# Final merge pass moved from a two-slot to a three-slot ring of smaller chunks, and edge keys copied and broadcast earlier in each batch step

A Trainium2 kernel in raw Bass, reviewed for correctness before it was run.

## The reference

~~~python
import numpy as np
import jax
import jax.numpy as jnp
def _softmax(x, axis=-1):
    return jax.nn.softmax(x, axis=axis)
def _gelu(x):
    return jax.nn.gelu(x, approximate=True)
def _silu(x):
    return jax.nn.silu(x)
def _sigmoid(x):
    return jax.nn.sigmoid(x)
def _layernorm(x, axis=-1, eps=1e-05):
    m = jnp.mean(x, axis=axis, keepdims=True)
    v = jnp.var(x, axis=axis, keepdims=True)
    return (x - m) / jnp.sqrt(v + eps)
def _scatter_add(tgt, idx, src, axis=0):
    return tgt.at[idx].add(src)
def _segment_sum(src, seg, n):
    return jax.ops.segment_sum(src, seg, n)
kernel_name = 'mk_gnn_preln_d2_gnn_r32_1da0a9'
def setup_inputs(seed: int=0):
    np.random.seed(seed)
    _w = jnp.asarray
    def _rec_inputs():
        import jax
        import jax.numpy as jnp
        _gk = jax.random.key(seed)
        x = -0.000202 + 1 * jax.random.normal(jax.random.fold_in(_gk, 1), (50000, 64), jnp.float32)
        src = jax.random.randint(jax.random.fold_in(_gk, 2), (50000,), 0, 50000, jnp.int32)
        dst = jnp.minimum((50000 * jax.random.uniform(jax.random.fold_in(_gk, 3), (50000,)) ** 2.0).astype(jnp.int32), 49999)
        _o = jnp.argsort(dst, stable=True)
        src = src[_o]
        dst = dst[_o]
        return (x, src, dst)
    x, src, dst = _rec_inputs()
    def _L0_gnn_setup():
        import jax, jax.numpy as jnp
        import numpy as np
        N_NODES = 3125
        N_EDGES = 1250000
        D_IN = 64
        D_OUT = 64
        key = jax.random.key(seed)
        k1, k2, k3, k4, k5 = jax.random.split(key, 5)
        x = jax.random.normal(k1, (N_NODES, D_IN), dtype=jnp.float32)
        edge_index = jax.random.randint(k2, (2, N_EDGES), 0, N_NODES, dtype=jnp.int64)
        w_neigh = jax.random.normal(k3, (D_OUT, D_IN), dtype=jnp.float32) / np.sqrt(D_IN)
        w_self = jax.random.normal(k4, (D_OUT, D_IN), dtype=jnp.float32) / np.sqrt(D_IN)
        b_self = jax.random.normal(k5, (D_OUT,), dtype=jnp.float32) * 0.01
        return {'x': x, 'edge_index': edge_index, 'w_neigh': w_neigh, 'w_self': w_self, 'b_self': b_self}
    _L0_gnn_all = _L0_gnn_setup()
    _L0_gnn_in = {k: v for k, v in _L0_gnn_all.items() if k in ('w_neigh', 'w_self', 'b_self')}
    del _L0_gnn_all
    def _L1_gnn_setup():
        import jax, jax.numpy as jnp
        import numpy as np
        N, E, D = (50000, 25000, 64)
        key = jax.random.key(seed)
        ks = jax.random.split(key, 8)
        s = 1.0 / np.sqrt(2 * D)
        inp = {'node_emb': jax.random.normal(ks[0], (N, D), dtype=jnp.float32), 'edge_index': jax.random.randint(ks[1], (2, E), 0, N, dtype=jnp.int64), 'W1': jax.random.normal(ks[2], (2 * D, D), dtype=jnp.float32) * s, 'b1': jnp.zeros((D,), dtype=jnp.float32), 'W2': jax.random.normal(ks[3], (D, D), dtype=jnp.float32) * (1.0 / np.sqrt(D)), 'b2': jnp.zeros((D,), dtype=jnp.float32), 'Wg': jax.random.normal(ks[4], (D, D), dtype=jnp.float32) * (1.0 / np.sqrt(D)), 'bg': jnp.zeros((D,), dtype=jnp.float32)}
        return inp
    _L1_gnn_all = _L1_gnn_setup()
    _L1_gnn_in = {k: v for k, v in _L1_gnn_all.items() if k in ('W1', 'b1', 'W2', 'b2', 'Wg', 'bg')}
    del _L1_gnn_all
    return {'x': x, 'src': src, 'dst': dst, 'L0_gnn_w_neigh': _L0_gnn_in['w_neigh'], 'L0_gnn_w_self': _L0_gnn_in['w_self'], 'L0_gnn_b_self': _L0_gnn_in['b_self'], 'L1_gnn_W1': _L1_gnn_in['W1'], 'L1_gnn_b1': _L1_gnn_in['b1'], 'L1_gnn_W2': _L1_gnn_in['W2'], 'L1_gnn_b2': _L1_gnn_in['b2'], 'L1_gnn_Wg': _L1_gnn_in['Wg'], 'L1_gnn_bg': _L1_gnn_in['bg']}
def reference(x, src, dst, L0_gnn_w_neigh, L0_gnn_w_self, L0_gnn_b_self, L1_gnn_W1, L1_gnn_b1, L1_gnn_W2, L1_gnn_b2, L1_gnn_Wg, L1_gnn_bg):
    import jax
    import jax.numpy as jnp
    def _L0_gnn_ref(x, edge_index, w_neigh, w_self, b_self):
        import jax, jax.numpy as jnp
        import numpy as np
        N_NODES = 3125
        N_EDGES = 1250000
        D_IN = 64
        D_OUT = 64
        num_nodes = x.shape[0]
        src, dst = (edge_index[0], edge_index[1])
        agg = jax.ops.segment_sum(x[src], dst, num_segments=num_nodes)
        degree = jax.ops.segment_sum(jnp.ones_like(dst, dtype=x.dtype), dst, num_segments=num_nodes)
        degree = jnp.maximum(degree, 1.0)
        agg = agg / degree[:, None]
        return agg @ w_neigh.T + x @ w_self.T + b_self
    def _L1_gnn_ref(node_emb, edge_index, W1, b1, W2, b2, Wg, bg):
        import jax, jax.numpy as jnp
        import numpy as np
        src, dst = (edge_index[0], edge_index[1])
        pair_emb = jnp.concatenate([node_emb[src], node_emb[dst]], axis=-1)
        h = jax.nn.relu(pair_emb @ W1 + b1)
        interaction = h @ W2 + b2
        gate = jax.nn.sigmoid(interaction @ Wg + bg)
        gated = interaction * gate
        N = node_emb.shape[0]
        summed = jax.ops.segment_sum(gated, src, num_segments=N)
        counts = jax.ops.segment_sum(jnp.ones((src.shape[0],), dtype=gated.dtype), src, num_segments=N)
        pooled = summed / jnp.maximum(counts, 1.0)[:, None]
        return pooled
    edge_index = jnp.stack([src, dst])
    h = jnp.maximum(_layernorm(x, axis=-1), 0.0)
    x = x + _L0_gnn_ref(h, edge_index, L0_gnn_w_neigh, L0_gnn_w_self, L0_gnn_b_self)
    h = jnp.maximum(_layernorm(x, axis=-1), 0.0)
    x = x + _L1_gnn_ref(h, edge_index, L1_gnn_W1, L1_gnn_b1, L1_gnn_W2, L1_gnn_b2, L1_gnn_Wg, L1_gnn_bg)
    return x
_drawn_inputs = setup_inputs
def setup_inputs(seed=0):
    import zlib
    import numpy as np
    out = dict(_drawn_inputs(seed))
    spreads = {'L1_gnn_b1': (0.0, 0.433), 'L1_gnn_b2': (0.0, 0.1), 'L1_gnn_bg': (0.0, 0.8)}
    factors = {'L0_gnn_b_self': 7.755}
    for name, (base, spread) in spreads.items():
        noise = np.random.default_rng([zlib.crc32(name.encode()), seed]).standard_normal(out[name].shape)
        drawn = base * np.exp(spread * noise) if base else spread * noise
        out[name] = jnp.asarray(drawn.astype(out[name].dtype))
    for name, factor in factors.items():
        out[name] = (out[name] * factor).astype(out[name].dtype)
    return out
~~~

## The kernel before

This version passed the check below.

~~~python
from collections import namedtuple
from contextlib import ExitStack
import numpy as np
import concourse.bass as bass
from concourse import mybir
F32 = mybir.dt.float32
I32 = mybir.dt.int32
ALU = mybir.AluOpType
ACT = mybir.ActivationFunctionType
AX = mybir.AxisListType
N = 50000
D = 64
P = 128
COLS = N // P
TAIL = N - P * COLS
BT = 5
RING = 3
TRIPS = COLS // (RING * BT)
BATCHES = RING * TRIPS + 1
ROW = D + 1
PEELED = 2
ZERO_ROWS = 392
ZERO_DMAS = 14
LATE_ROWS = 414
LATE_DMAS = TRIPS - 1 - PEELED
CHUNK = 39
CHUNKS = COLS // CHUNK
LEAD = 1
EPS = 1e-5
Batch = namedtuple("Batch", "layer trip u g parts tiles")
def batch(layer, trip, u):
    return Batch(layer, trip, u, layer * BATCHES + RING * trip + u, P, BT)
def tail(layer):
    return Batch(layer, TRIPS, 0, layer * BATCHES + RING * TRIPS, TAIL, 1)
def before(b, back=1):
    if isinstance(b.trip, int) and RING * b.trip + b.u < back:
        return None
    at = b.u - back
    return batch(b.layer, b.trip + at // RING, at % RING)
def after(b, ahead):
    at = b.u + ahead
    if isinstance(b.trip, int) and RING * b.trip + at >= RING * TRIPS:
        return tail(b.layer) if RING * b.trip + at == RING * TRIPS else None
    return batch(b.layer, b.trip + at // RING, at % RING)
def slot_free(b):
    return b.g if b.layer and isinstance(b.trip, int) and b.trip == 0 and b.u == 0 else b.g - RING + 1
def gathered_by(b):
    earlier = (TRIPS * BT + (b.u == 0)) * b.layer
    return 16 * (earlier + (1 + b.layer) * (b.trip * BT + b.tiles))
def scatters(trip, tiles, table):
    while tiles < 0:
        trip, tiles = trip - 1, tiles + RING * BT
    return trip * ((RING * BT + 1 - table) // 2) + (tiles + 1 - table) // 2
def until(engine, semaphore, value):
    if isinstance(value, int) and value <= 0:
        return
    engine.wait_ge(semaphore, value)
def every_batch(engine, layer, step):
    for trip in range(PEELED):
        for u in range(RING):
            step(batch(layer, trip, u))
    with engine.Fori(PEELED, TRIPS - 1) as trip:
        for u in range(RING):
            step(batch(layer, trip, u))
    for u in range(RING):
        step(batch(layer, TRIPS - 1, u))
    step(tail(layer))
def every_chunk(engine, step):
    for s in range(2):
        step(0, s)
    with engine.Fori(1, CHUNKS // 2) as pair:
        for s in range(2):
            step(pair, s)
def build(nc, x, src, dst, w_neigh, w_self, b_self, W1, b1, W2, b2, Wg, bg, out):
    ctx = ExitStack()
    with ctx:
        def sb(name, shape, dt=F32):
            return ctx.enter_context(nc.sbuf_tensor(name, shape, dt))
        def sem(name):
            return ctx.enter_context(nc.semaphore(name))
        def dram(name, shape):
            return nc.dram_tensor(name, shape, F32, kind="Internal").ap()
        tables = [[dram("sums_in_a", [ZERO_ROWS * P, ROW]), dram("sums_in_b", [ZERO_ROWS * P, ROW])],
                  [dram("sums_out_a", [LATE_ROWS * P, ROW]), dram("sums_out_b", [LATE_ROWS * P, ROW])]]
        x1 = dram("x1", [N, D])
        xs = sb("xs", [P, COLS, D])
        xs_tail = sb("xs_tail", [TAIL, D])
        edges = sb("edges", [P, 2, COLS], I32)
        edges_tail = sb("edges_tail", [TAIL, 2, 1], I32)
        take = sb("take", [P, RING, 2, BT], I32)
        rows = sb("rows", [P, RING, BT, 2, D])
        xc = sb("xc", [P, RING, BT, 2, D])
        sq = sb("sq", [P, BT, 2, D])
        row_sum = sb("row_sum", [P, 2 * BT])
        neg_mean = sb("neg_mean", [P, 2 * BT])
        sq_sum = sb("sq_sum", [P, 2 * BT])
        var = sb("var", [P, 2 * BT])
        half_bits = sb("half_bits", [P, 2 * BT], I32)
        guess = sb("guess", [P, 4, 2 * BT])
        y2 = sb("y2", [P, 2 * BT])
        vy2 = sb("vy2", [P, 2 * BT])
        hT = sb("hT", [P, BT * P])
        aT = sb("aT", [D + 1, BT * P])
        gate = sb("gate", [P, BT, D])
        msg = sb("msg", [P, BT, ROW])
        key = sb("key", [P, RING, BT])
        later = sb("later", [P, RING, BT, P])
        rank = sb("rank", [P, RING, BT])
        to_spare = sb("to_spare", [P, BT])
        shift = sb("shift", [P, BT])
        put = sb("put", [P, RING, BT], I32)
        summed = sb("summed", [P, RING, BT, ROW])
        chunk_a = sb("chunk_a", [P, 2, CHUNK, ROW])
        chunk_b = sb("chunk_b", [P, 2, CHUNK, ROW])
        count = sb("count", [P, CHUNK])
        count1 = sb("count1", [P, CHUNK])
        per_count = sb("per_count", [P, CHUNK])
        zeros = sb("zeros", [P, ZERO_ROWS * ROW // ZERO_DMAS])
        ident = sb("ident", [P, P])
        lower = sb("lower", [P, P])
        spare_i = sb("spare_i", [P, 1], I32)
        spare = sb("spare", [P, 1])
        ones_row = sb("ones_row", [1, P])
        pick_last = sb("pick_last", [1, D + 1])
        w_in = sb("w_in", [P, P])
        w_in_T = sb("w_in_T", [P, P])
        b_in = sb("b_in", [1, D])
        w1 = sb("w1", [P, D])
        b1_col = sb("b1_col", [D, 1])
        w2 = sb("w2", [D + 1, D])
        w2T = sb("w2T", [D, D + 1])
        wg = sb("wg", [D, D])
        bg_row = sb("bg_row", [1, D])
        w2g = sb("w2g", [D + 1, 2 * D])
        ps_key = ctx.enter_context(nc.psum_tensor("ps_key", [P, 1024], F32))
        ps_T = ctx.enter_context(nc.psum_tensor("ps_T", [P, 1024], F32))
        ps_a = ps_T
        ps_out = ctx.enter_context(nc.psum_tensor("ps_out", [P, 1024], F32))
        ps_sums = ctx.enter_context(nc.psum_tensor("ps_sums", [P, 512], F32))
        ps_sum = ps_sums[:, 0:BT * ROW].rearrange("p (t f) -> p t f", f=ROW)
        proj = ps_out[:, 0:BT * P].rearrange("p (t f) -> p t f", f=P)
        loaded_edges = sem("loaded_edges")
        loaded_weights = sem("loaded_weights")
        built = sem("built")
        cleared_w_in = sem("cleared_w_in")
        zeros_ready = sem("zeros_ready")
        constants = sem("constants")
        spare_ready = sem("spare_ready")
        weights_T = sem("weights_T")
        w_copied = sem("w_copied")
        w2g_done = sem("w2g_done")
        w2g_ready = sem("w2g_ready")
        cleared = [[sem(f"cleared{ly}{k}") for k in range(2)] for ly in range(2)]
        keys_ready = sem("keys_ready")
        key_spread = sem("key_spread")
        take_ready = sem("take_ready")
        gathered = [sem(f"gathered{u}") for u in range(RING)]
        nodes_loaded = [sem(f"nodes_loaded{u}") for u in range(RING)]
        summed_rows = sem("summed_rows")
        mean_ready = sem("mean_ready")
        centred = sem("centred")
        squared = sem("squared")
        sq_summed = sem("sq_summed")
        newton = sem("newton")
        normed = sem("normed")
        transposed = sem("transposed")
        hT_ready = sem("hT_ready")
        hidden = sem("hidden")
        aT_ready = sem("aT_ready")
        projected = sem("projected")
        self_added = sem("self_added")
        gate_ready = sem("gate_ready")
        msg_ready = sem("msg_ready")
        later_ready = sem("later_ready")
        spare_step = sem("spare_step")
        put_ready = sem("put_ready")
        combined = sem("combined")
        summed_ready = sem("summed_ready")
        scattered = [[sem(f"scattered{ly}{k}") for k in range(2)] for ly in range(2)]
        pool_passed = sem("pool_passed")
        chunk_loaded = [sem(f"chunk_loaded{s}") for s in range(2)]
        chunk_step = sem("chunk_step")
        chunk_ready = sem("chunk_ready")
        stored_x1 = sem("stored_x1")
        stored_out = sem("stored_out")
        block = ctx.enter_context(nc.Block())
        def node_cols(a, c0, n):
            return a[0:P * COLS, :].rearrange("(p c) f -> p c f", p=P)[:, bass.ds(c0, n), :]
        @block.sync
        def _(sp):
            for w, e in enumerate((src, dst)):
                sp.dma_start(edges[:, w, :], e[0:P * COLS].rearrange("(p c) -> p c", p=P)).then_inc(loaded_edges, 16)
                sp.dma_start(edges_tail[:, w, :], e[P * COLS:N].unsqueeze(1)).then_inc(loaded_edges, 16)
            def load_nodes(b):
                until(sp, centred, slot_free(b))
                if b.tiles == BT:
                    cols = node_cols(x, (b.trip * RING + b.u) * BT, BT)
                    sp.dma_start(rows[:, b.u, :, 1, :], cols).then_inc(nodes_loaded[b.u], 16)
                    sp.dma_start(xs[:, bass.ds((b.trip * RING + b.u) * BT, BT), :], cols).then_inc(nodes_loaded[b.u], 16)
                else:
                    sp.dma_start(rows[0:TAIL, b.u, 0, 1, :], x[P * COLS:N, :]).then_inc(nodes_loaded[b.u], 16)
                    sp.dma_start(xs_tail[:, :], x[P * COLS:N, :]).then_inc(nodes_loaded[b.u], 16)
                if not isinstance(b.trip, int) and b.u == 1:
                    w = LATE_ROWS * ROW // LATE_DMAS
                    for k in range(2):
                        piece = tables[1][k].rearrange("(p c) f -> p (c f)", p=P)[:, bass.ds((b.trip - PEELED) * w, w)]
                        sp.dma_start(piece, zeros[:, 0:w]).then_inc(cleared[1][k], 16)
            every_batch(sp, 0, load_nodes)
            for layer in range(2):
                for k in range(2):
                    sp.wait_ge(scattered[layer][k], 16 * scatters(TRIPS, 1, k))
                def load_chunk(pair, s):
                    done = layer * (CHUNKS + 1) + 2 * pair + s
                    until(sp, chunk_ready, done if layer and isinstance(pair, int) and s == 0 else done - 1)
                    for k, chunk in enumerate((chunk_a, chunk_b)):
                        sp.dma_start(chunk[:, s, :, :], node_cols(tables[layer][k], pair * 2 * CHUNK + s * CHUNK, CHUNK))\
                          .then_inc(chunk_loaded[s], 16)
                every_chunk(sp, load_chunk)
                sp.wait_ge(chunk_ready, layer * (CHUNKS + 1) + CHUNKS - 1)
                for k, chunk in enumerate((chunk_a, chunk_b)):
                    sp.dma_start(chunk[0:TAIL, 0, 0, :], tables[layer][k][P * COLS:N, :]).then_inc(chunk_loaded[0], 16)
            sp.wait_ge(stored_out, 16 * (CHUNKS + 1))
        @block.gpsimd
        def _(pool):
            pool.memset(ident[:, :], 0.0).then_inc(built, 1)
            pool.memset(lower[:, :], 1.0).then_inc(built, 1)
            pool.wait_ge(built, 2)
            pool.affine_select(out=ident[:, :], in_=ident[:, :], compare_op=ALU.not_equal, fill=1.0,
                               base=0, pattern=[[-1, P]], channel_multiplier=1).then_inc(built, 1)
            pool.affine_select(out=lower[:, :], in_=lower[:, :], compare_op=ALU.is_ge, fill=0.0,
                               base=0, pattern=[[-1, P]], channel_multiplier=1).then_inc(built, 1)
            pool.iota(spare_i[:, :], pattern=[[0, 1]], base=N, channel_multiplier=1).then_inc(built, 1)
            last_node = pool.to_reg(N - 1)
            last_row = pool.to_reg(N + P - 1)
            def gather(b, t, w):
                pool.indirect_dma_start(
                    rows[0:b.parts, b.u, t, w, :], None, (x1 if b.layer else x)[:, :],
                    bass.IndirectOffsetOnAxis(ap=take[0:b.parts, b.u, w, t:t + 1], axis=0),
                    bounds_check=last_node, oob_is_err=True, compute_op=ALU.bypass).then_inc(gathered[b.u], 16)
            def scatter(b, t):
                k = (b.u * BT + t) % 2
                done = scattered[b.layer][k]
                if isinstance(b.trip, int) and (RING * b.trip + b.u) * BT + t < 2:
                    pool.wait_ge(cleared[b.layer][k], 16 * (LATE_DMAS if b.layer else ZERO_DMAS))
                else:
                    pool.wait_ge(done, 16 * scatters(b.trip, b.u * BT + t, k))
                pool.sem_inc(pool_passed, 1)
                pool.indirect_dma_start(
                    tables[b.layer][k][:, :],
                    bass.IndirectOffsetOnAxis(ap=put[0:b.parts, b.u, t:t + 1], axis=0),
                    summed[0:b.parts, b.u, t, :], None,
                    bounds_check=last_row, oob_is_err=True, compute_op=ALU.add).then_inc(done, 16)
            def scatter_ready(b):
                pool.wait_ge(put_ready, b.g + 1)
                pool.wait_ge(summed_ready, b.g + 1)
                pool.sem_inc(pool_passed, 1)
            def step(b):
                pool.wait_ge(take_ready, b.g + 1)
                until(pool, centred, slot_free(b))
                pool.sem_inc(pool_passed, 1)
                old = before(b, RING)
                for t in range(BT + LEAD):
                    if t < b.tiles:
                        for w in range(1 + b.layer):
                            gather(b, t, w)
                    if old and t >= LEAD:
                        if t == LEAD:
                            scatter_ready(old)
                        scatter(old, t - LEAD)
            for layer in range(2):
                if layer:
                    pool.wait_ge(stored_x1, 16 * (CHUNKS + 1))
                    pool.sem_inc(pool_passed, 1)
                every_batch(pool, layer, step)
                for b in (batch(layer, TRIPS - 1, 1), batch(layer, TRIPS - 1, 2), tail(layer)):
                    scatter_ready(b)
                    for t in range(b.tiles):
                        scatter(b, t)
        @block.vector
        def _(dve):
            nc.vector.memset(zeros[:, :], 0.0).then_inc(zeros_ready, 1)
            nc.vector.memset(w_in[:, :], 0.0).then_inc(cleared_w_in, 1)
            nc.vector.memset(ones_row[:, :], 1.0).then_inc(constants, 1)
            nc.vector.memset(pick_last[:, :], 0.0).then_inc(constants, 1)
            nc.vector.memset(aT[:, :], 1.0).then_inc(constants, 1)
            nc.vector.memset(msg[:, :, :], 1.0).then_inc(constants, 1)
            dve.wait_ge(constants, 2)
            nc.vector.memset(pick_last[:, D:D + 1], 1.0).then_inc(constants, 1)
            dve.wait_ge(built, 5)
            nc.vector.tensor_copy(spare[:, :], spare_i[:, :]).then_inc(spare_ready, 1)
            dve.wait_ge(loaded_edges, 64)
            def copy_indices(b):
                if b.tiles == BT:
                    nc.vector.tensor_copy(take[:, b.u, :, :], edges[:, :, bass.ds((b.trip * RING + b.u) * BT, BT)])\
                      .then_inc(take_ready, 1)
                else:
                    nc.vector.tensor_copy(take[0:TAIL, b.u, :, 0:1], edges_tail[:, :, :]).then_inc(take_ready, 1)
            def finish(b):
                n, q = b.tiles, b.parts
                dve.wait_ge(later_ready, b.g + 1)
                nc.vector.tensor_scalar(to_spare[0:q, 0:n], key[0:q, b.u, 0:n], -1.0, spare[0:q, :],
                                        ALU.mult, ALU.add).then_inc(spare_step, 1)
                dve.wait_ge(spare_step, b.g * 2 + 1)
                nc.vector.scalar_tensor_tensor(out=shift[0:q, 0:n], in0=rank[0:q, b.u, 0:n], scalar=1.5,
                                               in1=to_spare[0:q, 0:n], op0=ALU.is_gt, op1=ALU.mult)\
                  .then_inc(spare_step, 1)
                dve.wait_ge(spare_step, b.g * 2 + 2)
                if not isinstance(b.trip, int) or b.trip > 0:
                    for k in range(2):
                        dve.wait_ge(scattered[b.layer][k], 16 * scatters(b.trip, (b.u + 1 - RING) * BT, k))
                nc.vector.tensor_tensor(put[0:q, b.u, 0:n], shift[0:q, 0:n], key[0:q, b.u, 0:n], ALU.add)\
                  .then_inc(put_ready, 1)
                dve.wait_ge(projected, b.g + 1)
                if b.layer == 0:
                    dve.wait_ge(msg_ready, b.g + 1)
                    mine = xs[:, bass.ds((b.trip * RING + b.u) * BT, BT), :] if n == BT else xs_tail[:, :].unsqueeze(1)
                    nc.vector.tensor_tensor(mine, mine, proj[0:q, 0:n, D:2 * D], ALU.add).then_inc(self_added, 1)
                else:
                    dve.wait_ge(gate_ready, b.g - BATCHES + 1)
                    dve.wait_ge(combined, b.g)
                    nc.vector.tensor_tensor(msg[0:q, 0:n, 0:D], proj[0:q, 0:n, 0:D], gate[0:q, 0:n, :], ALU.mult)\
                      .then_inc(msg_ready, 1)
            def find_groups(b):
                n, q = b.tiles, b.parts
                way = 1 - b.layer
                until(dve, key_spread, slot_free(b))
                until(dve, put_ready, slot_free(b))
                own = edges[:, way, bass.ds((b.trip * RING + b.u) * BT, BT)] if n == BT else edges_tail[:, way, :]
                nc.vector.tensor_scalar(key[0:q, b.u, 0:n], own, 1.0, None, ALU.mult).then_inc(keys_ready, 1)
                until(dve, combined, slot_free(b))
                dve.wait_ge(key_spread, b.g + 1)
                dve.wait_ge(keys_ready, b.g + 1)
                for t in range(n):
                    last = nc.vector.scalar_tensor_tensor(
                        out=later[0:q, b.u, t, 0:q], in0=ps_key[0:q, t * P:t * P + q], scalar=key[0:q, b.u, t:t + 1],
                        in1=lower[0:q, 0:q], op0=ALU.is_equal, op1=ALU.mult, accum_out=rank[0:q, b.u, t:t + 1])
                last.then_inc(later_ready, 1)
            def step(b):
                n, q, now = b.tiles, b.parts, b.g + 1
                dve.wait_ge(gathered[b.u], gathered_by(b))
                if b.layer == 0:
                    dve.wait_ge(nodes_loaded[b.u], 32 * (b.trip + 1))
                raw = rows[0:q, b.u, 0:n, :, :].rearrange("p t w d -> p (t w) d")
                mid = xc[0:q, b.u, 0:n, :, :].rearrange("p t w d -> p (t w) d")
                r = slice(0, 2 * n)
                nc.vector.tensor_reduce(row_sum[0:q, r], raw, AX.X, ALU.add).then_inc(summed_rows, 1)
                dve.wait_ge(summed_rows, now)
                nc.vector.tensor_scalar(neg_mean[0:q, r], row_sum[0:q, r], -1.0 / D, None, ALU.mult)\
                  .then_inc(mean_ready, 1)
                until(dve, transposed, slot_free(b))
                dve.wait_ge(mean_ready, now)
                nc.vector.tensor_tensor(mid, raw, neg_mean[0:q, r].unsqueeze(2).to_broadcast([q, 2 * n, D]), ALU.add)\
                  .then_inc(centred, 1)
                if after(b, RING):
                    copy_indices(after(b, RING))
                if before(b):
                    finish(before(b))
                dve.wait_ge(squared, now)
                nc.vector.tensor_reduce(sq_sum[0:q, r], sq[0:q, 0:n, :, :].rearrange("p t w d -> p (t w) d"), AX.X,
                                        ALU.add).then_inc(sq_summed, 1)
                dve.wait_ge(sq_summed, now)
                nc.vector.tensor_scalar(var[0:q, r], sq_sum[0:q, r], 1.0 / D, EPS, ALU.mult, ALU.add).then_inc(newton, 1)
                dve.wait_ge(newton, b.g * 12 + 1)
                nc.vector.tensor_scalar(half_bits[0:q, r], var[0:q, r].bitcast(I32), 1, None,
                                        ALU.logical_shift_right).then_inc(newton, 1)
                dve.wait_ge(newton, b.g * 12 + 2)
                nc.vector.tensor_scalar(guess[0:q, 0, r].bitcast(I32), half_bits[0:q, r], -1.0, float(0x5F3759DF),
                                        ALU.mult, ALU.add).then_inc(newton, 1)
                for k in range(3):
                    dve.wait_ge(newton, b.g * 12 + 3 + 3 * k)
                    nc.vector.tensor_tensor(y2[0:q, r], guess[0:q, k, r], guess[0:q, k, r], ALU.mult).then_inc(newton, 1)
                    dve.wait_ge(newton, b.g * 12 + 4 + 3 * k)
                    nc.vector.scalar_tensor_tensor(out=vy2[0:q, r], in0=y2[0:q, r], scalar=-0.5, in1=var[0:q, r],
                                                   op0=ALU.mult, op1=ALU.mult).then_inc(newton, 1)
                    dve.wait_ge(newton, b.g * 12 + 5 + 3 * k)
                    nc.vector.scalar_tensor_tensor(out=guess[0:q, k + 1, r], in0=vy2[0:q, r], scalar=1.5,
                                                   in1=guess[0:q, k, r], op0=ALU.add, op1=ALU.mult).then_inc(newton, 1)
                dve.wait_ge(newton, b.g * 12 + 12)
                nc.vector.tensor_tensor(mid, mid, guess[0:q, 3, r].unsqueeze(2).to_broadcast([q, 2 * n, D]), ALU.mult)\
                  .then_inc(normed, 1)
                if after(b, 1):
                    find_groups(after(b, 1))
            for layer in range(2):
                for u in range(RING):
                    copy_indices(batch(layer, 0, u))
                find_groups(batch(layer, 0, 0))
                every_batch(dve, layer, step)
                finish(tail(layer))
                def merge_chunk(layer, a, b, mine, q, n, loads, s, at):
                    dve.wait_ge(chunk_loaded[s], loads)
                    nc.vector.tensor_tensor(count[0:q, 0:n], a[:, :, D], b[:, :, D], ALU.add).then_inc(chunk_step, 1)
                    nc.vector.tensor_tensor(a[:, :, 0:D], a[:, :, 0:D], b[:, :, 0:D], ALU.add).then_inc(chunk_step, 1)
                    dve.wait_ge(chunk_step, at * 5 + 1)
                    nc.vector.tensor_scalar(count1[0:q, 0:n], count[0:q, 0:n], 1.0, None, ALU.max).then_inc(chunk_step, 1)
                    dve.wait_ge(chunk_step, at * 5 + 3)
                    nc.vector.reciprocal(per_count[0:q, 0:n], count1[0:q, 0:n]).then_inc(chunk_step, 1)
                    dve.wait_ge(chunk_step, at * 5 + 4)
                    nc.vector.tensor_tensor(a[:, :, 0:D], a[:, :, 0:D],
                                            per_count[0:q, 0:n].unsqueeze(2).to_broadcast([q, n, D]), ALU.mult)\
                      .then_inc(chunk_step, 1)
                    dve.wait_ge(chunk_step, at * 5 + 5)
                    nc.vector.tensor_tensor(mine, mine, a[:, :, 0:D], ALU.add).then_inc(chunk_ready, 1)
                dve.wait_ge(self_added, BATCHES)
                def step_chunk(pair, s, layer=layer):
                    loads = 32 * (layer * (CHUNKS // 2 + (s == 0)) + pair + 1)
                    merge_chunk(layer, chunk_a[:, s, :, :], chunk_b[:, s, :, :],
                                xs[:, bass.ds(pair * 2 * CHUNK + s * CHUNK, CHUNK), :], P, CHUNK, loads, s,
                                layer * (CHUNKS + 1) + 2 * pair + s)
                every_chunk(dve, step_chunk)
                merge_chunk(layer, chunk_a[0:TAIL, 0, 0:1, :], chunk_b[0:TAIL, 0, 0:1, :], xs_tail[:, :].unsqueeze(1),
                            TAIL, 1, 32 * (layer + 1) * (CHUNKS // 2 + 1), 0, layer * (CHUNKS + 1) + CHUNKS)
        @block.scalar
        def _(act):
            act.wait_ge(zeros_ready, 1)
            for c in range(ZERO_DMAS):
                for k in range(2):
                    w = ZERO_ROWS * ROW // ZERO_DMAS
                    act.dma_start(tables[0][k].rearrange("(p c) f -> p (c f)", p=P)[:, c * w:(c + 1) * w],
                                  zeros[:, :]).then_inc(cleared[0][k], 16)
                if c == 0:
                    act.wait_ge(cleared_w_in, 1)
                    act.dma_start(w_in[0:D, 0:D], w_neigh[:, :]).then_inc(loaded_weights, 16)
                    act.dma_start(w_in[D:P, D:P], w_self[:, :]).then_inc(loaded_weights, 16)
                    act.dma_start(b_in[:, :], b_self.unsqueeze(0)).then_inc(loaded_weights, 16)
                    act.dma_start(w1[:, :], W1[:, :]).then_inc(loaded_weights, 16)
                    act.dma_start(b1_col[:, :], b1.unsqueeze(1)).then_inc(loaded_weights, 16)
                    act.dma_start(w2[0:D, :], W2[:, :]).then_inc(loaded_weights, 16)
                    act.dma_start(w2[D:D + 1, :], b2.unsqueeze(0)).then_inc(loaded_weights, 16)
                    act.dma_start(wg[:, :], Wg[:, :]).then_inc(loaded_weights, 16)
                    act.dma_start(bg_row[:, :], bg.unsqueeze(0)).then_inc(loaded_weights, 16)
            act.wait_ge(weights_T, 1)
            nc.scalar.activation(w_in_T[:, :], ps_T[:, 0:P], ACT.Copy).then_inc(w_copied, 1)
            nc.scalar.activation(w2T[:, :], ps_T[0:D, P:P + D + 1], ACT.Copy).then_inc(w_copied, 1)
            nc.scalar.activation(w2g[:, 0:D], w2[:, :], ACT.Copy).then_inc(w2g_ready, 1)
            act.wait_ge(w2g_done, 1)
            nc.scalar.activation(w2g[:, D:2 * D], ps_out[0:D + 1, 0:D], ACT.Copy).then_inc(w2g_ready, 1)
            def take_sums(b):
                act.wait_ge(combined, b.g + 1)
                if not isinstance(b.trip, int) or b.trip > 0:
                    for k in range(2):
                        act.wait_ge(scattered[b.layer][k], 16 * scatters(b.trip, (b.u + 1 - RING) * BT, k))
                nc.scalar.activation(summed[0:b.parts, b.u, 0:b.tiles, :], ps_sum[0:b.parts, 0:b.tiles, :], ACT.Copy)\
                  .then_inc(summed_ready, 1)
            def step(b):
                n, q, now = b.tiles, b.parts, b.g + 1
                until(act, sq_summed, b.g)
                act.wait_ge(centred, now)
                nc.scalar.activation(sq[0:q, 0:n, :, :], xc[0:q, b.u, 0:n, :, :], ACT.Square).then_inc(squared, 1)
                if before(b):
                    take_sums(before(b))
                until(act, projected, b.g)
                act.wait_ge(transposed, now)
                w = (n - 1) * P + q
                nc.scalar.activation(hT[:, 0:w], ps_T[:, 0:w], ACT.Relu).then_inc(hT_ready, 1)
                if b.layer == 0:
                    until(act, combined, b.g)
                    act.wait_ge(projected, now)
                    nc.scalar.activation(msg[0:q, 0:n, 0:D], proj[0:q, 0:n, 0:D], ACT.Copy).then_inc(msg_ready, 1)
                else:
                    act.wait_ge(hidden, b.g - BATCHES + 1)
                    nc.scalar.activation(aT[0:D, 0:w], ps_a[0:D, 0:w], ACT.Relu, bias=b1_col[:, :]).then_inc(aT_ready, 1)
                    act.wait_ge(msg_ready, b.g)
                    act.wait_ge(projected, now)
                    nc.scalar.activation(gate[0:q, 0:n, :], proj[0:q, 0:n, D:2 * D], ACT.Sigmoid).then_inc(gate_ready, 1)
            for layer, (result, stored) in enumerate(((x1, stored_x1), (out, stored_out))):
                every_batch(act, layer, step)
                take_sums(tail(layer))
                def store_chunk(pair, s):
                    act.wait_ge(chunk_ready, layer * (CHUNKS + 1) + 2 * pair + s + 1)
                    c = pair * 2 * CHUNK + s * CHUNK
                    act.dma_start(node_cols(result, c, CHUNK), xs[:, bass.ds(c, CHUNK), :]).then_inc(stored, 16)
                every_chunk(act, store_chunk)
                act.wait_ge(chunk_ready, (layer + 1) * (CHUNKS + 1))
                act.dma_start(result[P * COLS:N, :], xs_tail[:, :]).then_inc(stored, 16)
            act.wait_ge(stored_out, 16 * (CHUNKS + 1))
        @block.tensor
        def _(pe):
            pe.wait_ge(built, 5)
            pe.wait_ge(loaded_weights, 16 * 9)
            nc.tensor.transpose(ps_T[:, 0:P], w_in[:, :], ident[:, :])
            nc.tensor.transpose(ps_T[0:D, P:P + D + 1], w2[:, :], ident[0:D + 1, 0:D + 1]).then_inc(weights_T, 1)
            pe.wait_ge(constants, 5)
            pe.wait_ge(w_copied, 2)
            nc.tensor.matmul(ps_out[0:D + 1, 0:D], w2T[:, :], wg[:, :], start=True, stop=False)
            nc.tensor.matmul(ps_out[0:D + 1, 0:D], pick_last[:, :], bg_row[:, :], start=False, stop=True)\
              .then_inc(w2g_done, 1)
            pe.wait_ge(w2g_ready, 2)
            def spread_keys(b):
                until(pe, later_ready, b.g)
                pe.wait_ge(keys_ready, b.g + 1)
                for t in range(b.tiles):
                    last = nc.tensor.transpose(ps_key[0:b.parts, t * P:t * P + b.parts],
                                               key[0:b.parts, b.u, t:t + 1].to_broadcast([b.parts, b.parts]),
                                               ident[0:b.parts, 0:b.parts])
                last.then_inc(key_spread, 1)
            def combine(b):
                pe.wait_ge(later_ready, b.g + 1)
                pe.wait_ge(msg_ready, b.g + 1)
                until(pe, summed_ready, b.g)
                for t in range(b.tiles):
                    last = nc.tensor.matmul(ps_sum[0:b.parts, t, :], later[0:b.parts, b.u, t, 0:b.parts],
                                            msg[0:b.parts, t, :], start=True, stop=True)
                last.then_inc(combined, 1)
            def step(b):
                n, q, now = b.tiles, b.parts, b.g + 1
                if before(b):
                    combine(before(b))
                until(pe, hT_ready, b.g)
                pe.wait_ge(normed, now)
                for t in range(n):
                    last = nc.tensor.transpose(ps_T[:, t * P:t * P + q],
                                               xc[0:q, b.u, t, :, :].rearrange("p w d -> p (w d)"), ident[0:q, 0:q])
                last.then_inc(transposed, 1)
                if after(b, 1):
                    spread_keys(after(b, 1))
                until(pe, msg_ready, b.g)
                if b.layer == 0:
                    until(pe, self_added, b.g)
                    pe.wait_ge(hT_ready, now)
                    for t in range(n):
                        nc.tensor.matmul(proj[0:q, t, :], hT[:, t * P:t * P + q], w_in_T[:, :], start=True, stop=False)
                        last = nc.tensor.matmul(proj[0:q, t, D:2 * D], ones_row[:, 0:q], b_in[:, :], start=False,
                                                stop=True)
                    last.then_inc(projected, 1)
                else:
                    until(pe, aT_ready, b.g - BATCHES)
                    pe.wait_ge(hT_ready, now)
                    w = (n - 1) * P + q
                    for lo in range(0, w, 512):
                        hi = min(w, lo + 512)
                        last = nc.tensor.matmul(ps_a[0:D, lo:hi], w1[:, :], hT[:, lo:hi], start=True, stop=True)
                    last.then_inc(hidden, 1)
                    pe.wait_ge(aT_ready, b.g - BATCHES + 1)
                    for t in range(n):
                        last = nc.tensor.matmul(proj[0:q, t, :], aT[:, t * P:t * P + q], w2g[:, :], start=True,
                                                stop=True)
                    last.then_inc(projected, 1)
            for layer in range(2):
                spread_keys(batch(layer, 0, 0))
                every_batch(pe, layer, step)
                combine(tail(layer))
_INS = ['x', 'src', 'dst', 'L0_gnn_w_neigh', 'L0_gnn_w_self', 'L0_gnn_b_self', 'L1_gnn_W1', 'L1_gnn_b1', 'L1_gnn_W2',
        'L1_gnn_b2', 'L1_gnn_Wg', 'L1_gnn_bg']
def kernel(**inputs):
    import concourse.bacc as _bacc
    from concourse.bass_utils import run_bass_kernel_spmd as _run
    nc = _bacc.Bacc("TRN2", target_bir_lowering=False, num_devices=1)
    arrays, args = {}, []
    for name in _INS:
        a = np.ascontiguousarray(inputs[name])
        arrays[f"in_{name}_dram"] = a
        args.append(nc.dram_tensor(f"in_{name}_dram", a.shape, mybir.dt.from_np(a.dtype), kind="ExternalInput").ap())
    args.append(nc.dram_tensor("out_0_dram", (N, D), F32, kind="ExternalOutput").ap())
    build(nc, *args)
    return _run(nc, [arrays], core_ids=[0]).results[0]["out_0_dram"]
~~~

## The change

The merge of the two partial-sum tables now streams 26-column chunks through three slots, so the loads can run further ahead of the adds in the same SBUF space. The copy of the next batch's keys is split out of `find_groups` into `copy_keys` and placed right after the centring. TensorE can then broadcast those keys before it waits for the current batch's normalised rows. The rank computation at the end of the Vector step should find its PSUM operand ready.

~~~diff
--- before.py
+++ after.py
@@ -22,10 +22,11 @@
 ZERO_ROWS = 392
 ZERO_DMAS = 14
 LATE_ROWS = 414
 LATE_DMAS = TRIPS - 1 - PEELED
-CHUNK = 39
+CHUNK = 26
 CHUNKS = COLS // CHUNK
+CHUNK_RING = 3
 LEAD = 1
 EPS = 1e-5
 Batch = namedtuple("Batch", "layer trip u g parts tiles")
 def batch(layer, trip, u):
@@ -65,13 +66,13 @@
     for u in range(RING):
         step(batch(layer, TRIPS - 1, u))
     step(tail(layer))
 def every_chunk(engine, step):
-    for s in range(2):
+    for s in range(CHUNK_RING):
         step(0, s)
-    with engine.Fori(1, CHUNKS // 2) as pair:
-        for s in range(2):
-            step(pair, s)
+    with engine.Fori(1, CHUNKS // CHUNK_RING) as turn:
+        for s in range(CHUNK_RING):
+            step(turn, s)
 def build(nc, x, src, dst, w_neigh, w_self, b_self, W1, b1, W2, b2, Wg, bg, out):
     ctx = ExitStack()
     with ctx:
         def sb(name, shape, dt=F32):
@@ -109,10 +110,10 @@
         to_spare = sb("to_spare", [P, BT])
         shift = sb("shift", [P, BT])
         put = sb("put", [P, RING, BT], I32)
         summed = sb("summed", [P, RING, BT, ROW])
-        chunk_a = sb("chunk_a", [P, 2, CHUNK, ROW])
-        chunk_b = sb("chunk_b", [P, 2, CHUNK, ROW])
+        chunk_a = sb("chunk_a", [P, CHUNK_RING, CHUNK, ROW])
+        chunk_b = sb("chunk_b", [P, CHUNK_RING, CHUNK, ROW])
         count = sb("count", [P, CHUNK])
         count1 = sb("count1", [P, CHUNK])
         per_count = sb("per_count", [P, CHUNK])
         zeros = sb("zeros", [P, ZERO_ROWS * ROW // ZERO_DMAS])
@@ -177,9 +178,9 @@
         combined = sem("combined")
         summed_ready = sem("summed_ready")
         scattered = [[sem(f"scattered{ly}{k}") for k in range(2)] for ly in range(2)]
         pool_passed = sem("pool_passed")
-        chunk_loaded = [sem(f"chunk_loaded{s}") for s in range(2)]
+        chunk_loaded = [sem(f"chunk_loaded{s}") for s in range(CHUNK_RING)]
         chunk_step = sem("chunk_step")
         chunk_ready = sem("chunk_ready")
         stored_x1 = sem("stored_x1")
         stored_out = sem("stored_out")
@@ -208,16 +209,17 @@
             every_batch(sp, 0, load_nodes)
             for layer in range(2):
                 for k in range(2):
                     sp.wait_ge(scattered[layer][k], 16 * scatters(TRIPS, 1, k))
-                def load_chunk(pair, s):
-                    done = layer * (CHUNKS + 1) + 2 * pair + s
-                    until(sp, chunk_ready, done if layer and isinstance(pair, int) and s == 0 else done - 1)
+                def load_chunk(turn, s):
+                    done = layer * (CHUNKS + 1) + CHUNK_RING * turn + s
+                    first = layer and isinstance(turn, int) and s == 0
+                    until(sp, chunk_ready, done if first else done - CHUNK_RING + 1)
                     for k, chunk in enumerate((chunk_a, chunk_b)):
-                        sp.dma_start(chunk[:, s, :, :], node_cols(tables[layer][k], pair * 2 * CHUNK + s * CHUNK, CHUNK))\
+                        sp.dma_start(chunk[:, s, :, :], node_cols(tables[layer][k], (turn * CHUNK_RING + s) * CHUNK, CHUNK))\
                           .then_inc(chunk_loaded[s], 16)
                 every_chunk(sp, load_chunk)
-                sp.wait_ge(chunk_ready, layer * (CHUNKS + 1) + CHUNKS - 1)
+                sp.wait_ge(chunk_ready, layer * (CHUNKS + 1) + CHUNKS - CHUNK_RING + 1)
                 for k, chunk in enumerate((chunk_a, chunk_b)):
                     sp.dma_start(chunk[0:TAIL, 0, 0, :], tables[layer][k][P * COLS:N, :]).then_inc(chunk_loaded[0], 16)
             sp.wait_ge(stored_out, 16 * (CHUNKS + 1))
         @block.gpsimd
@@ -319,15 +321,17 @@
                     dve.wait_ge(gate_ready, b.g - BATCHES + 1)
                     dve.wait_ge(combined, b.g)
                     nc.vector.tensor_tensor(msg[0:q, 0:n, 0:D], proj[0:q, 0:n, 0:D], gate[0:q, 0:n, :], ALU.mult)\
                       .then_inc(msg_ready, 1)
-            def find_groups(b):
+            def copy_keys(b):
                 n, q = b.tiles, b.parts
                 way = 1 - b.layer
                 until(dve, key_spread, slot_free(b))
                 until(dve, put_ready, slot_free(b))
                 own = edges[:, way, bass.ds((b.trip * RING + b.u) * BT, BT)] if n == BT else edges_tail[:, way, :]
                 nc.vector.tensor_scalar(key[0:q, b.u, 0:n], own, 1.0, None, ALU.mult).then_inc(keys_ready, 1)
+            def find_groups(b):
+                n, q = b.tiles, b.parts
                 until(dve, combined, slot_free(b))
                 dve.wait_ge(key_spread, b.g + 1)
                 dve.wait_ge(keys_ready, b.g + 1)
                 for t in range(n):
@@ -352,8 +356,10 @@
                 nc.vector.tensor_tensor(mid, raw, neg_mean[0:q, r].unsqueeze(2).to_broadcast([q, 2 * n, D]), ALU.add)\
                   .then_inc(centred, 1)
                 if after(b, RING):
                     copy_indices(after(b, RING))
+                if after(b, 1):
+                    copy_keys(after(b, 1))
                 if before(b):
                     finish(before(b))
                 dve.wait_ge(squared, now)
                 nc.vector.tensor_reduce(sq_sum[0:q, r], sq[0:q, 0:n, :, :].rearrange("p t w d -> p (t w) d"), AX.X,
@@ -382,8 +388,9 @@
                     find_groups(after(b, 1))
             for layer in range(2):
                 for u in range(RING):
                     copy_indices(batch(layer, 0, u))
+                copy_keys(batch(layer, 0, 0))
                 find_groups(batch(layer, 0, 0))
                 every_batch(dve, layer, step)
                 finish(tail(layer))
                 def merge_chunk(layer, a, b, mine, q, n, loads, s, at):
@@ -400,16 +407,16 @@
                       .then_inc(chunk_step, 1)
                     dve.wait_ge(chunk_step, at * 5 + 5)
                     nc.vector.tensor_tensor(mine, mine, a[:, :, 0:D], ALU.add).then_inc(chunk_ready, 1)
                 dve.wait_ge(self_added, BATCHES)
-                def step_chunk(pair, s, layer=layer):
-                    loads = 32 * (layer * (CHUNKS // 2 + (s == 0)) + pair + 1)
+                def step_chunk(turn, s, layer=layer):
+                    loads = 32 * (layer * (CHUNKS // CHUNK_RING + (s == 0)) + turn + 1)
                     merge_chunk(layer, chunk_a[:, s, :, :], chunk_b[:, s, :, :],
-                                xs[:, bass.ds(pair * 2 * CHUNK + s * CHUNK, CHUNK), :], P, CHUNK, loads, s,
-                                layer * (CHUNKS + 1) + 2 * pair + s)
+                                xs[:, bass.ds((turn * CHUNK_RING + s) * CHUNK, CHUNK), :], P, CHUNK, loads, s,
+                                layer * (CHUNKS + 1) + CHUNK_RING * turn + s)
                 every_chunk(dve, step_chunk)
                 merge_chunk(layer, chunk_a[0:TAIL, 0, 0:1, :], chunk_b[0:TAIL, 0, 0:1, :], xs_tail[:, :].unsqueeze(1),
-                            TAIL, 1, 32 * (layer + 1) * (CHUNKS // 2 + 1), 0, layer * (CHUNKS + 1) + CHUNKS)
+                            TAIL, 1, 32 * (layer + 1) * (CHUNKS // CHUNK_RING + 1), 0, layer * (CHUNKS + 1) + CHUNKS)
         @block.scalar
         def _(act):
             act.wait_ge(zeros_ready, 1)
             for c in range(ZERO_DMAS):
@@ -464,11 +471,11 @@
                     nc.scalar.activation(gate[0:q, 0:n, :], proj[0:q, 0:n, D:2 * D], ACT.Sigmoid).then_inc(gate_ready, 1)
             for layer, (result, stored) in enumerate(((x1, stored_x1), (out, stored_out))):
                 every_batch(act, layer, step)
                 take_sums(tail(layer))
-                def store_chunk(pair, s):
-                    act.wait_ge(chunk_ready, layer * (CHUNKS + 1) + 2 * pair + s + 1)
-                    c = pair * 2 * CHUNK + s * CHUNK
+                def store_chunk(turn, s):
+                    act.wait_ge(chunk_ready, layer * (CHUNKS + 1) + CHUNK_RING * turn + s + 1)
+                    c = (turn * CHUNK_RING + s) * CHUNK
                     act.dma_start(node_cols(result, c, CHUNK), xs[:, bass.ds(c, CHUNK), :]).then_inc(stored, 16)
                 every_chunk(act, store_chunk)
                 act.wait_ge(chunk_ready, (layer + 1) * (CHUNKS + 1))
                 act.dma_start(result[P * COLS:N, :], xs_tail[:, :]).then_inc(stored, 16)
@@ -504,16 +511,16 @@
             def step(b):
                 n, q, now = b.tiles, b.parts, b.g + 1
                 if before(b):
                     combine(before(b))
+                if after(b, 1):
+                    spread_keys(after(b, 1))
                 until(pe, hT_ready, b.g)
                 pe.wait_ge(normed, now)
                 for t in range(n):
                     last = nc.tensor.transpose(ps_T[:, t * P:t * P + q],
                                                xc[0:q, b.u, t, :, :].rearrange("p w d -> p (w d)"), ident[0:q, 0:q])
                 last.then_inc(transposed, 1)
-                if after(b, 1):
-                    spread_keys(after(b, 1))
                 until(pe, msg_ready, b.g)
                 if b.layer == 0:
                     until(pe, self_added, b.g)
                     pe.wait_ge(hT_ready, now)
~~~

## The check

The check is the build for the chip, then a run in the instruction-level simulator with its race detector on. The run must end, and the outputs must be finite and agree with the reference within bounds. The ways it can end:

A. it passes
B. a data race: two accesses to the same memory (SBUF, PSUM or DRAM) that nothing orders, a PSUM bank conflict among them
C. a semaphore race: a wait that different increments can meet, or an increment or clear that is not ordered with a wait and can change what the wait sees
D. deadlock or hang: instructions wait on each other for ever, whether the build finds the cycle, the simulator stops, or the run times out
E. NaN or inf turns up in an output or on the way
F. wrong values: finite, but they differ from the reference by more than the check allows
G. a read of memory that was never written or still holds another tile's data, or an access out of bounds
H. the build refuses the kernel: no space, an operand or instruction that the hardware rules do not allow, or a check of the builder such as low-precision accumulation
I. the chip stops the program with an error

## The review, before the run

Numbers: COLS = 390, CHUNK = 26, CHUNKS = 15 with no remainder, 5 turns of 3 slots, TAIL = 80, BATCHES = 79. Each chunk buffer takes 3·26·65·4 = 20280 bytes per partition, the same as 2·39·65·4, so space does not change.

**Chunk slot reuse.** Chunk j uses slot j mod 3 and may be loaded once chunk j−3 has merged, which is `chunk_ready` ≥ j−2 plus 16 per layer. The code waits for `done - CHUNK_RING + 1`, exactly that.
- The first value inside the Fori is 3−2 = 1. Peeled values of zero or less are skipped.
- The layer 0 tail reuses slot 0 after chunk 12, ready at 13. The wait is 15−3+1 = 13.
- In layer 1, j=0 follows that tail and waits for 16 through `first`. j=1 waits for 15, with its slot free at 14. j=2 waits for 16, with its slot free at 15.

**Load counts.** Slot 0 receives 5 loads and a tail per layer, the others 5. `CHUNKS // CHUNK_RING + (s == 0)` gives 6 or 5, and the tail waits for 32·6 and 32·12. Each value needs both DMAs in full. The next pair on that semaphore is issued only after the merge that consumed the previous pair, so no early increment can satisfy the wait.

**Merge and store counts.** `chunk_step` still gets five increments per merge, and `at` runs 0..15, then 16..31. The stores wait for the matching `chunk_ready`. Fifteen stores and a tail give 16·16, which both the gpsimd wait and the final waits use. The largest column is (4·3+2)·26 = 364, ending at 390.

**Key slot overwrite, the place deserving least trust.** For c = b+1, `copy_keys` writes slot c.u before `finish(before(b))`.
- The old occupant in steady state is batch b−2. `until(dve, put_ready, slot_free(b))` asks for b.g−1, already produced by `finish` of b−2 in the previous step. Vector therefore does not wait on its own future work.
- `finish` of b−1 and `find_groups(b)` use the other two slots.
- `key_spread` ≥ b.g−1 covers TensorE's read of the old keys.
- At the layer edge, the tail (g=78) and batch 79 share slot 0. `slot_free` returns 79, and `copy_keys(batch(layer, 0, 0))` runs after `finish(tail(layer))`. Batches 80 and 81 need 77 and 78 and wait for 78 and 79.
- `keys_ready` still rises once per batch, and `find_groups` keeps its own wait on it.
- `rank` reuse remains ordered, because the `put_ready` wait now comes earlier on the same engine.

**ps_key.** It has one buffer. TensorE writes keys b+1 after `later_ready` ≥ b.g+1, so all Vector reads for b are done. Vector reads after `key_spread`. The tensor has its own two banks, so the earlier broadcast cannot collide with ps_T, ps_out or ps_sums.

**Deadlock.** In TensorE step b, the combine of b−1 needs `msg_ready`. In layer 1 that comes from `finish` of b−1 in Vector step b. That in turn needs the projection of b−1 and the combine of b−2, both in TensorE step b−1, and never the spread of b+1. The spread needs `find_groups(b)` from Vector step b−1 and `copy_keys(b+1)`, which precedes `finish`. The scatters that `finish` waits for concern batches up to b−4 and do not depend on the new order. The first step closes too: the spread of batch 1 needs `later_ready` 1 and `keys_ready` 2, both available before the transposes. After the tail, `after` returns None on both engines.

**Unchanged by the new order.** ps_T and ps_a reuse is gated by `hT_ready` and `aT_ready`, xc by `transposed`, and proj by `self_added` or `msg_ready`. Nothing leaned on `key_spread` to imply that the transposes had finished. The arithmetic is the same. Register offsets use forms already present, such as `(b.trip * RING + b.u) * BT`.

Chances: A 92%, B 3%, C 1%, D 2%, E 0.3%, F 0.7%, G 0.5%, H 0.4%, I 0.1%.

Forecast: A.

## The result

The version passed the check.

## Which parts matter

Each of these was run through the same check:

- the change without its part at lines 113 to 181 (from `chunk_a = sb("chunk_a", [P, 2, CHUNK, ROW])`) of the kernel before: was refused by the build ("IndexError: index 2 for dimension 1 is out of range [0, 2) for [128, 2, 26, 65]. Note bass does not support negative indexing. /   line 190, in build: @block.sync /   line 220, in _: every_chunk(sp, load_chunk)")
- the change without its part at lines 468 to 515 (from `def store_chunk(pair, s):`) of the kernel before: failed with a data race ("RaceCondition: Single-core race (core 0) / WRITE(x1) without proper synchronization with prior op WRITE(x1) that updates stored_x1 to 48, but this WRITE only waited on stored_x1 >= 0. Both are SDMA packets (numbered per (queue, engine) ring, over the whole run, in the order their producers registered them): prior is packets on HWDGE queue of Activation (qActDynamicHW) engines 0,1,2,3,4,5,6,7,8,9,10,11,12,13,14,15 (#39 on engine 0); current is packets on HWDGE queue of Activation (qActDynamicHW) engines 0,1,2,3,4,5,6,7,8,9,10,11,12,13,14,15 (#40 on engine")

## Why

The change has two halves: a three-slot merge ring, and an earlier key copy and key broadcast. Both rest on reuse distances that, away from the layer edge, still equal the number of slots.

**Chunk slots.** COLS is 390, so CHUNK = 26 gives 15 chunks, five turns of three. Chunk j follows j−3 in its slot. `until(sp, chunk_ready, done if first else done - CHUNK_RING + 1)` asks for `done - 2`, the count at which j−3 has merged. The layer-0 tail reuses slot 0 after chunk 12, which is merged at 13, and its wait is 15 − 3 + 1 = 13. Layer 1's first load follows that tail and waits for 16 through `first`. Without that case it would wait for 14, and the tail's merge would still come first by a longer path: the load also waits for the layer-1 scatters, which follow gpsimd's wait on `stored_x1`, which includes the tail's store (not run).

The run with `chunk_a`, `chunk_b` and `chunk_loaded` left at two was refused: "index 2 for dimension 1 is out of range [0, 2) for [128, 2, 26, 65]". The build therefore refuses a chunk buffer with fewer slots than the loop uses.

**Load counts.** Slot 0 takes six pairs of DMAs per layer, the other slots five, which is `CHUNKS // CHUNK_RING + (s == 0)`. The waits are for multiples of 32, both DMAs in full. The next pair on a semaphore is issued only after the previous pair's merge.

**Stores.** `c = (turn * CHUNK_RING + s) * CHUNK` gives every (turn, s) its own 26 columns. The old formula, `pair * 2 * CHUNK + s * CHUNK`, under a three-step loop gives 52 for both (0, 2) and (1, 0). The run without this part failed on exactly such a pair: a WRITE(x1) against the store that "updates stored_x1 to 48", the third one. The columns are inferred from the formula, since the message does not name them. No semaphore orders two stores; only disjoint columns make them safe. The old formula would also stop at column 286 and leave the rest unstored, but the race came first.

**Keys.** In Vector step b, `copy_keys(after(b, 1))` now precedes `finish(before(b))`. The old occupant of slot (b+1) mod 3 is batch b−2. `until(dve, put_ready, slot_free(b))`, called for b+1, asks for b.g − 1, which `finish` of b−2 produced one step earlier. A wait one higher would need `finish` of b−1, which stands later on the same engine, so Vector would stop for ever (not run). A ring of two would meet the same wall (not run). At the layer edge `slot_free` returns 79, and `finish(tail(layer))` comes before layer 1's first copy.

`find_groups` no longer holds the `put_ready` wait that protects `rank`. The wait is still earlier in Vector's program, and `finish` of the old batch is earlier too.

**ps_key.** The earlier broadcast of b+1 still waits for `later_ready` of batch b, whose reads were made in Vector step b−1. In code order TensorE has `combine(b−1)`, then the spread of b+1, then the transposes of b. Vector has `copy_keys(b+1)`, then `finish(b−1)`, then `find_groups(b+1)`. In layer 1 `combine(b−1)` waits for `finish(b−1)`, which needs nothing from the spread of b+1, so no cycle closes. Consumers of the transposes wait on `transposed` itself, so nothing relied on `key_spread` coming after them.

**Not settled.** The run without lines 468 to 515 also put the broadcast back after the transposes. It failed at the layer-0 stores, so it says nothing separate about the broadcast. No run left out `copy_keys` alone. Only the pass and the code support the key half, and nothing shows a speed gain.

## On a chip

The pass does not show whether the change is faster: each table load falls from 128·39·65·4 = 1,297,920 bytes to 865,280, and "DMA: Bandwidth & Descriptors" in the Trainium skill puts the half-efficiency size near 860 KB, with a fixed cost of about 2 µs per DMA, in a fit for DMAs issued from GpSimd; these loads are issued from `sp`. The transfer sizes rest on the code and the cost on that page; no timing on a chip is shown.

## The review in hindsight

The forecast was right. The deciding step was the key slot paragraph, which found that `copy_keys` for b+1 asks for a `put_ready` count already produced by `finish` of b−2: "Vector therefore does not wait on its own future work." The chunk slot arithmetic, with the layer-0 tail and the `first` case worked out, closed the other half.

The stores got less than they deserved. The review counted them (16·16) and bounded the largest start column at 364, but a bound and a count do not show that the fifteen ranges are disjoint. The left-out run shows that this was the property at stake: with the old formula two stores hit the same columns of x1 and raced. The new formula, (turn·3 + s)·26, is plainly one-to-one, so the conclusion was unaffected.

## What to carry to other kernels

When a ring changes depth, recompute every formula that holds the old depth, among them buffer shape, semaphore list, reuse wait, load count, and the addresses on the load, merge and store sides. Check that addresses are disjoint across slots and turns as well as in range; here a store formula left at the old depth made two unordered DMA writes overlap and failed as a race. An old buffer depth was caught already at the build.
